# A change to a kernel

A Trainium2 kernel in raw Bass. Each change is traced through the code before it is run; then its result is given, and at the end why.

## The inputs

The reference program's inputs, by name, type and shape:

~~~text
x: float32 [32, 64, 256]
ctx_512: float32 [32, 1601, 128]
L0_xattn_Wq: float32 [256, 256]
L0_xattn_bq: float32 [256]
L0_xattn_Wk: float32 [128, 256]
L0_xattn_bk: float32 [256]
L0_xattn_Wv: float32 [128, 256]
L0_xattn_bv: float32 [256]
L0_xattn_Wo: float32 [256, 256]
L0_xattn_bo: float32 [256]
L0_attn_w_qkv: float32 [256, 768]
L0_ffn_gate_w: float32 [8, 256]
L0_ffn_rms_w: float32 [256]
L0_ffn_W1: float32 [8, 704, 256]
L0_ffn_W2: float32 [8, 704, 256]
L0_ffn_W3: float32 [8, 256, 704]
L1_xattn_Wq: float32 [256, 256]
L1_xattn_Wkv: float32 [512, 128]
L1_xattn_Wo: float32 [256, 256]
L1_attn_W_in: float32 [1024, 256]
L1_attn_W_out: float32 [256, 512]
L1_attn_conv_w_fwd: float32 [512, 4]
L1_attn_conv_b_fwd: float32 [512]
L1_attn_Wx_fwd: float32 [96, 512]
L1_attn_Wdt_fwd: float32 [512, 64]
L1_attn_bdt_fwd: float32 [512]
L1_attn_A_log_fwd: float32 [512, 16]
L1_attn_D_fwd: float32 [512]
L1_attn_conv_w_rev: float32 [512, 4]
L1_attn_conv_b_rev: float32 [512]
L1_attn_Wx_rev: float32 [96, 512]
L1_attn_Wdt_rev: float32 [512, 64]
L1_attn_bdt_rev: float32 [512]
L1_attn_A_log_rev: float32 [512, 16]
L1_attn_D_rev: float32 [512]
L1_ffn_wi_w: float32 [1024, 256]
L1_ffn_wo_w: float32 [256, 1024]
L1_ffn_lora_As: float32 [8, 16, 256]
L1_ffn_lora_Bs: float32 [8, 1024, 16]
L1_ffn_top_k_indices: int32 [2]
L1_ffn_top_k_values: float32 [2]
~~~

## The kernel

This version passes the check below. Parts that the changes do not touch are left out, as marked.

~~~python
import concourse.bass as bass
from concourse import mybir
from concourse.alu_op_type import AluOpType as ALU
from contextlib import ExitStack
F32 = mybir.dt.float32
F32R = mybir.dt.float32r
U32 = mybir.dt.uint32
I32 = mybir.dt.int32
ACT = mybir.ActivationFunctionType
AX = mybir.AxisListType
ds = bass.ds
P = 128
B, LQ, D = 32, 64, 256
LKV, DC = 1601, 128
H, DH = 16, 16
TOK = B * LQ
NT = TOK // P
KD = D // P
NB = 512
NBLK = TOK // NB
TPB = NB // P
# ... lines 22 to 25 left out
NE, DE = 8, 704
# ... lines 27 to 33 left out
DI, NS, KC, R = 512, 16, 4, 64
CI = DI // P
# ... lines 36 to 39 left out
    def sb(name, shape, dt=F32):
        return ctx.enter_context(nc.sbuf_tensor(name, shape, dt))
    def ps(name, shape, dt=F32):
        return ctx.enter_context(nc.psum_tensor(name, shape, dt))
    def sem(name):
        s = ctx.enter_context(nc.semaphore(name))
        sem.taken.append(s)
        return s
    sem.taken = []
# ... lines 49 to 61 left out
def layer_norm(nc, tag, x_sb, xnT, ident, rms=None, rows=None, loads=None):
    UT = 4
    with ExitStack() as ctx:
        sb, ps, sem = alloc(nc, ctx)
# ... lines 66 to 178 left out
    sb, ps, sem = alloc(nc, ctx)
# ... lines 180 to 199 left out
        for n, (c, blk) in enumerate(parts):
# ... lines 201 to 209 left out
        for n, (c, blk) in enumerate(parts):
# ... lines 211 to 213 left out
def cross_attention(nc, tag, x_sb, ident, x_sel, pair_mask, ctxT, wq, wk, wv, wo, bq, bv, bo):
# ... lines 215 to 254 left out
    ORDER = PROLOGUE + [op for s in range(STEPS) for op in step_ops(s)] + [("P", STEPS - 1), ("S", B - 1), ("W", B // 2 - 1)]
    AT = {op: n for n, op in enumerate(ORDER)}
    READS = {"act": 0, "dve": 0}
    READ = []
# ... lines 259 to 262 left out
    with ExitStack() as ctx:
        sb, ps, sem = alloc(nc, ctx)
# ... lines 265 to 334 left out
        bias = sb(f"{tag}_bias", [P, D])
# ... lines 336 to 338 left out
        const_done = sem(f"{tag}_const_done")
# ... lines 340 to 343 left out
        act_free = sem(f"{tag}_act_free")
        dve_free = sem(f"{tag}_dve_free")
        max_done = sem(f"{tag}_max_done")
        score_ready = [sem(f"{tag}_score_ready{ph}") for ph in range(2)]
        exp_done = sem(f"{tag}_exp_done")
# ... lines 349 to 352 left out
        def bank(op):
            return misc_ps[:, AT[op] % NMB, :]
        def last_maximum(b, n):
            return max((("M", b, n, j) for j in range(QUADS)), key=lambda op: AT[op])
        def made(e, op):
            e.wait_ge(misc_ready, AT[op] + 1)
        def read_out(e, op):
            reader, n = READ[AT[op]]
            e.wait_ge(act_free if reader == "act" else dve_free, n)
# ... lines 362 to 369 left out
        def _(pe):
            def open_bank(op):
                if AT[op] >= NMB:
                    read_out(pe, ORDER[AT[op] - NMB])
                return bank(op)
# ... lines 375 to 418 left out
            def spread_sums(op):
                b = op[1]
                dst = open_bank(op)
# ... lines 422 to 424 left out
            def project_out(op):
                dst = open_bank(op)
# ... lines 427 to 431 left out
            def weigh(op):
                s = op[1]
                g = s % NG
                dst = open_bank(op)
# ... lines 436 to 438 left out
                for h, i in enumerate(mine):
                    for r in range(GROUPS):
                        c, half = r // 2, r % 2
# ... lines 442 to 448 left out
            def scores(s):
# ... lines 450 to 463 left out
                def score(n, strips):
                    h, c = parts[n]
                    for j in strips:
                        rows = slice(j * 32, (j + 1) * 32)
# ... lines 468 to 526 left out
        def _(act):
# ... lines 528 to 536 left out
            def keep_values(op):
                g = op[1] % NG
                rows, n = slice(0, keys(tiles(g)[0])), len(tiles(g))
# ... lines 540 to 550 left out
            for s in range(STEPS):
                u, g = divmod(s, NG)
                rows, n = slice(0, keys(tiles(g)[0])), len(tiles(g)) * 2 * P
# ... lines 554 to 606 left out
        def _(dve):
# ... lines 608 to 626 left out
            HALF = GROUPS * LQ // 2
            def invert(op, half):
                read_out(dve, op)
                of = slice(half * HALF, (half + 1) * HALF)
# ... lines 631 to 639 left out
            def gather(op):
                b, g = divmod(op[1], NG)
                total = u_sb[:, b % 2, :, :].rearrange("p r q -> p (r q)")
                made(dve, op)
                if g == 0:
                    nc.vector.tensor_copy(total, bank(op)[:, 0:GROUPS * LQ]).then_inc(dve_free, 1)
                else:
                    read_out(dve, ("P", op[1] - 1))
                    nc.vector.tensor_tensor(total, bank(op)[:, 0:GROUPS * LQ], total, ALU.add).then_inc(dve_free, 1)
# ... lines 649 to 686 left out
def self_attention(nc, x_sb, ident, a):
    QUADS = 4
    HEAD_PAIRS = D // (2 * DH)
    HALF = HEAD_PAIRS // 2
    VB = 3
    with ExitStack() as ctx:
        sb, ps, sem = alloc(nc, ctx)
# ... lines 694 to 733 left out
        x_done = sem("s_x_done")
        block = open_block(nc, ctx, sem)
        FOLDS = 3
        def tokens(t):
            return slice(t * P, (t + 1) * P)
# ... lines 739 to 745 left out
        def _(pool):
            def add_up(t):
                pool.wait_ge(probs_done, t + 1)
                if t > 0:
                    pool.wait_ge(sums_done, t)
                w = probs[:, t % 2, :, :, :].rearrange("p n s k -> p (n s) k")
                nc.gpsimd.tensor_tensor(folded[:, :, 0:32], w[:, :, 0:32], w[:, :, 32:64], ALU.add).then_inc(fold_done, 1)
                pool.wait_ge(fold_done, FOLDS * t + 1)
                nc.gpsimd.tensor_tensor(folded[:, :, 0:16], folded[:, :, 0:16], folded[:, :, 16:32], ALU.add
                                        ).then_inc(fold_done, 1)
                pool.wait_ge(fold_done, FOLDS * t + 2)
                nc.gpsimd.tensor_tensor(folded[:, :, 0:8], folded[:, :, 0:8], folded[:, :, 8:16], ALU.add
                                        ).then_inc(fold_done, 1)
# ... lines 759 to 770 left out
        def _(pe):
            def project(t):
                if t > 0:
                    pe.wait_ge(kept, t)
                for c in range(2 * KD):
                    for k in range(KD):
                        ins = nc.tensor.matmul(qk_ps[:, c, :], w_sb[:, k, c * P:(c + 1) * P], xnT[:, k, tokens(t)],
                                               start=k == 0, stop=k == KD - 1)
                ins.then_inc(qk_done, 1)
                if t > 0:
                    pe.wait_ge(v_done, t)
                for k in range(KD):
                    ins = nc.tensor.matmul(value_ps[:, 0:D], xnT[:, k, tokens(t)], w_sb[:, k, 2 * D:3 * D],
                                           start=k == 0, stop=k == KD - 1)
                ins.then_inc(value_done, 1)
            def scores(t):
# ... lines 787 to 789 left out
                for c in range(KD):
                    for s in range(2):
                        for j in range(QUADS):
                            rows = slice(j * 32, (j + 1) * 32)
# ... lines 794 to 798 left out
            def turn(t):
                pe.wait_ge(probs_done, t + 1)
                for half in range(2):
                    if t + half > 0:
                        pe.wait_ge(pT_done, 2 * t + half)
                    for i in range(HALF):
                        ins = nc.tensor.transpose(
                            pT_ps[:, i, :], probs[:, t % 2, half * HALF + i, :, :].rearrange("p s k -> p (s k)"),
                            ident[:, :])
                    ins.then_inc(trans_done, 1)
# ... lines 809 to 834 left out
        def _(act):
            def keep(t):
# ... lines 837 to 839 left out
                for h in range(2):
                    nc.scalar.activation(qz[:, t % 2, :, h, :],
                                         qk_ps[:, 0:KD, :].rearrange("p c (s q) -> p (c s) q", q=LQ), ACT.Copy,
                                         scale=mask[:, h:h + 1])
# ... lines 844 to 876 left out
        def _(dve):
# ... lines 878 to 889 left out
            def divide(t):
# ... lines 891 to 901 left out
                for s in range(2):
                    for h in range(2):
                        own = rows_of(h)
# ... lines 905 to 918 left out
        sb, ps, sem = alloc(nc, ctx)
# ... lines 920 to 940 left out
        sb, ps, inner_sem = alloc(nc, ctx)
# ... lines 942 to 969 left out
def route(nc, ctx, x_sb, ident, a, w1, w2, w3, rms_w, prob, slot, block_expert, slot_rows,
          rms_in, w_in, zeroed, zero_out, scattered):
    sb, ps, sem = alloc(nc, ctx)
    xnT = normed(nc, ctx, "m")
    rows = sb("m_rows", [P, NT, D])
# ... lines 975 to 1006 left out
    first = sb("m_first", [P, NT, NE])
# ... lines 1008 to 1014 left out
    before = sb("m_before", [P, NE, NT])
# ... lines 1016 to 1119 left out
def expert_blocks(nc, ctx, ident, w1, w2, w3, rms_w, block_expert, slot_rows, slot_out, w_in, scattered, stored):
    sb, ps, sem = alloc(nc, ctx)
    HN = DE // 2
    rows = sb("m_block_rows", [P, 2, D])
    yT = sb("m_yT", [P, 2, KD, P])
    gate = sb("m_gate", [P, 2, HN])
# ... lines 1126 to 1134 left out
    rows_turned = sem("m_rows_turned")
# ... lines 1136 to 1142 left out
    out_done = sem("m_out_done")
# ... lines 1144 to 1147 left out
    def steps(engine, step):
# ... lines 1149 to 1158 left out
    def _(sp):
# ... lines 1160 to 1162 left out
        def step(pair, j, b):
            n = pair * 2 + j
            if exists(b, 2):
                sp.wait_ge(rows_turned, n + 1)
                load(pair * 2 + 2, j)
            sp.wait_ge(out_done, n + 1)
            sp.dma_start(slot_out.rearrange("(b p) d -> b p d", p=P)[ds(n, 1), :, :].rearrange("b p d -> p (b d)"),
                         out[:, j, :]).then_inc(stored[j], 16)
# ... lines 1171 to 1174 left out
    def _(pe):
        def turn_rows(pair, j):
            n = pair * 2 + j
            pe.wait_ge(rows_in[j], pair * 16 + 16)
            pe.wait_ge(yT_done, n)
            for c in range(KD):
                ins = nc.tensor.transpose(yT_ps[:, c * P:(c + 1) * P], rows[:, j, c * P:(c + 1) * P], ident[:, :])
            ins.then_inc(rows_turned, 1)
# ... lines 1183 to 1195 left out
        def step(pair, j, b):
            n = pair * 2 + j
            pe.wait_ge(h_done, n + 1)
            pe.wait_ge(hT_done, n * 2)
            for c in range(EC):
                m = ELAST if c == EC - 1 else P
                ins = nc.tensor.transpose(hT_ps[0:m, c // CB, c % CB * P:(c % CB + 1) * P],
                                          h[:, :, :].rearrange("p a n -> p (a n)")[:, c * P:c * P + m], ident[:, :])
                if c in (CB - 1, EC - 1):
                    ins.then_inc(h_turned, 1)
            if exists(b, 1):
                products(pair + (1 if j else 0), 1 - j)
            if exists(b, 2):
                turn_rows(pair + 1, j)
            e = pe.value_load(block_expert[0:1, ds(n, 1)], min_val=0, max_val=NE - 1)
            pe.wait_ge(hT_done, n * 2 + 2)
            pe.wait_ge(out_done, n)
            for c in range(EC):
                m = ELAST if c == EC - 1 else P
                ins = nc.tensor.matmul(out_ps[:, 0:D], hT[0:m, c, :],
                                       w3[0:m, ds(e, 1), c, :].rearrange("p e n -> p (e n)"),
                                       start=c == 0, stop=c == EC - 1)
            ins.then_inc(out_made, 1)
# ... lines 1219 to 1224 left out
    def _(act):
        def take_rows(n, j):
            act.wait_ge(rows_turned, n + 1)
            for c in range(KD):
                ins = nc.scalar.activation(yT[:, j, c, :], yT_ps[:, c * P:(c + 1) * P], ACT.Copy, scale=rms_w[:, c:c + 1])
            ins.then_inc(yT_done, 1)
        def silu(n):
            act.wait_ge(up_done, n + 1)
            act.wait_ge(h_done, n)
            nc.scalar.activation(gate[:, :, :], up_ps[:, :, 0:HN], ACT.Silu).then_inc(gate_done, 1)
        def step(pair, j, b):
            n = pair * 2 + j
            act.wait_ge(h_turned, n * 2 + 1)
            act.wait_ge(out_made, n)
            nc.scalar.activation(hT[:, 0:CB, :].rearrange("p c n -> p (c n)"), hT_ps[:, 0, :], ACT.Copy
                                 ).then_inc(hT_done, 1)
            if exists(b, 1):
                silu(n + 1)
            if exists(b, 2):
                take_rows(n + 2, j)
# ... lines 1245 to 1247 left out
        steps(act, step)
    @block.vector
    def _(dve):
        def hidden(n):
            dve.wait_ge(gate_done, n + 1)
            dve.wait_ge(h_turned, n * 2)
            nc.vector.tensor_tensor(h[:, :, :], mul_ps[:, :, 0:HN], gate[:, :, :], ALU.mult).then_inc(h_done, 1)
        def step(pair, j, b):
            n = pair * 2 + j
            dve.wait_ge(h_turned, n * 2 + 2)
            dve.wait_ge(out_made, n)
            nc.vector.tensor_copy(hT[:, CB, :], hT_ps[:, 1, 0:P])
            nc.vector.tensor_copy(hT[0:ELAST, CB + 1, :], hT_ps[0:ELAST, 1, P:2 * P]).then_inc(hT_done, 1)
            if exists(b, 1):
                hidden(n + 1)
            dve.wait_ge(out_made, n + 1)
            if b is None or b > 1:
                dve.wait_ge(stored[j], pair * 16)
            nc.vector.tensor_copy(out[:, j, :], out_ps[:, 0:D]).then_inc(out_done, 1)
        hidden(0)
        steps(dve, step)
def mamba(nc, x_sb, ident, a):
    with ExitStack() as ctx:
        sb, _, outer_sem = alloc(nc, ctx)
# ... lines 1272 to 1289 stand in the diff
    with ExitStack() as ctx:
# ... lines 1291 to 1296 stand in the diff
            sp.dma_start(win[:, :, :], a["b_win"]).then_inc(w_in, 16)
            sp.dma_start(wout[:, :, :], a["b_wout"]).then_inc(dir_in, 16)
            for d, tag in enumerate("fr"):
                sp.dma_start(wx[:, d, :, :], a[f"b{tag}_wx"]).then_inc(dir_in, 16)
                sp.dma_start(wdt[:, d, :], a[f"b{tag}_wdt"]).then_inc(dir_in, 16)
                sp.dma_start(vecs[:, d, :, :], a[f"b{tag}_vecs"]).then_inc(dir_in, 16)
                sp.dma_start(a_log[:, d, :, :], a[f"b{tag}_a_log"]).then_inc(dir_in, 16)
        layer_norm(nc, "ln_b", x_sb, xnT, ident, loads=loads)
        x_ps = ps("b_x_ps", [P, 2, NB])
        z_ps = ps("b_z_ps", [P, 2, NB])
        dbl_ps = ps("b_dbl_ps", [ROWS, 2, NB])
        zeroed = sem("b_zeroed")
        x_done = sem("b_x_done")
# ... lines 1310 to 1319 left out
        def _(sp):
            with sp.Fori(0, NBLK) as blk:
                for d in range(2):
                    tokens = ds(blk * NB, NB)
                    sp.wait_ge(rows_done, blk * 2 + d + 3)
                    sp.dma_start(b_rows[d, :, tokens], xdbl[R:R + NS, d, tokens]).then_inc(rows_out, 16)
            sp.wait_ge(rows_out, NBLK * 2 * 16)
        @block.tensor
        def _(pe):
            pe.wait_ge(w_in, 16)
            pe.wait_ge(dir_in, 16 * DIR_LOADS)
            pe.sem_inc(x_moved, 2)
            pe.sem_inc(z_moved, 2)
            pe.sem_inc(rows_done, 2)
# ... lines 1334 to 1356 left out
        def _(act):
            act.wait_ge(zeroed, 1)
            def silu(blk, c):
                for d in range(2):
                    act.wait_ge(conv_step, blk * (CI * 2 * KC) + (c * 2 * KC + 2 * (KC - 1) + d + 1))
                    t = xc[:, d, c, ds(blk * NB, NB)]
                    nc.scalar.activation(t, t, ACT.Silu).then_inc(xc_done, 1)
            def take_rows(blk):
                for d in range(2):
                    act.wait_ge(dbl_done, blk * 2 + d + 1)
                    nc.scalar.activation(xdbl[:, d, ds(blk * NB, NB)], dbl_ps[:, d, :], ACT.Copy).then_inc(rows_done, 1)
            def input_block(blk, first=False):
                for c in range(CI):
                    act.wait_ge(x_done, blk * CI + (c + 1))
                    if not first or c > 1:
                        act.wait_ge(conv_step, blk * (CI * 2 * KC) + (c - 1) * 2 * KC)
                    nc.scalar.activation(xpad[:, c % 2, :, KC - 1:KC - 1 + LQ], by_sequence(x_ps[:, c % 2, :]), ACT.Copy
                                         ).then_inc(x_moved, 1)
                    act.wait_ge(z_done, blk * CI + (c + 1))
                    nc.scalar.activation(zs[:, c, ds(blk * NB, NB)], z_ps[:, c % 2, :], ACT.Silu).then_inc(z_moved, 1)
                    if c > 0:
                        silu(blk, c - 1)
                    elif not first:
                        silu(blk - 1, CI - 1)
                    if c == CI - 1 and not first:
                        take_rows(blk - 1)
            input_block(0, first=True)
            with act.Fori(1, NBLK) as blk:
                input_block(blk)
            silu(NBLK - 1, CI - 1)
            take_rows(NBLK - 1)
        @block.vector
        def _(dve):
            nc.vector.memset(xpad[:, :, :, 0:KC - 1], 0.0)
            nc.vector.memset(xpad[:, :, :, KC - 1 + LQ:], 0.0).then_inc(zeroed, 1)
            def convolve(blk, c):
                dve.wait_ge(x_moved, blk * CI + (c + 3))
                for tap in range(KC):
                    for d in range(2):
                        out = by_sequence(xc[:, d, c, ds(blk * NB, NB)])
                        off = KC - 1 - tap + KC - 1 if d else tap
                        window = xpad[:, c % 2, :, off:off + LQ]
                        if tap == 0:
                            ins = nc.vector.tensor_scalar(out, window, vecs[:, d, c, 0:1], vecs[:, d, c, KC:KC + 1],
                                                          ALU.mult, ALU.add)
                        else:
                            dve.wait_ge(conv_step, blk * (CI * 2 * KC) + (c * 2 * KC + 2 * (tap - 1) + d + 1))
                            ins = nc.vector.scalar_tensor_tensor(out, window, vecs[:, d, c, tap:tap + 1], out,
                                                                 ALU.mult, ALU.add)
                        ins.then_inc(conv_step, 1)
            dve.wait_ge(dir_in, 16 * DIR_LOADS)
            for c in range(CI):
                convolve(0, c)
            with dve.Fori(1, NBLK) as blk:
                for c in range(CI):
                    convolve(blk, c)
# ... lines 1413 to 1431 stand in the diff
    decay_ps = ps("b_decay_ps", [P, 2, NB])
    a_done = sem("b_a_done")
# ... lines 1434 to 1458 stand in the diff
        return p // NBLK, p % NBLK
    def inside(p):
# ... lines 1461 to 1615 stand in the diff
            for c in range(CI):
                ins = nc.vector.tensor_scalar(diag[:, d, c, :], ident[:, :], vecs[:, d, c, KC + 2:KC + 3], None, ALU.mult)
# ... lines 1618 to 1686 stand in the diff
        sb, ps, sem = alloc(nc, ctx)
        xnT = normed(nc, ctx, "f")
        wi = sb("f_wi", [P, KD, FF])
        wo = sb("f_wo", [P, CF, D])
        wk = sb("f_wk", [P, TOPK, KD, FF])
        lora_a = sb("f_lora_a", [RANK, TOPK, D])
        lora_b = sb("f_lora_b", [RANK, TOPK, FF])
        index = sb("f_index", [1, TOPK], I32)
        value = sb("f_value", [P, TOPK])
        i_in = sem("f_i_in")
        w_in = sem("f_w_in")
        lora_in = sem("f_lora_in")
        def loads(sp):
            sp.dma_start(index[:, :], a["f_index"]).then_inc(i_in, 16)
# ... lines 1701 to 1704 left out
            for k in range(TOPK):
                e = sp.value_load(index[0:1, k:k + 1], min_val=0, max_val=NE - 1)
# ... lines 1707 to 1710 left out
        layer_norm(nc, "ln_f", x_sb, xnT, ident, loads=loads)
# ... lines 1712 to 1724 left out
        out_ps = ps("f_out_ps", [P, TPB, NB])
# ... lines 1726 to 1740 left out
        x_done = sem("f_x_done")
# ... lines 1742 to 1744 left out
        def part(blk):
            return slice(blk * NB, (blk + 1) * NB)
        @block.tensor
        def _(pe):
            for free, n in ((h0_done, 2), (h1_done, 2), (h_done, 2), (h_lo_done, 2), (h_used, CF), (x_done, TPB)):
                pe.sem_inc(free, n)
# ... lines 1751 to 1757 left out
            with pe.Fori(0, NBLK) as blk:
# ... lines 1759 to 1770 left out
                pe.wait_ge(x_done, blk * TPB + TPB)
                for c in range(CF):
                    pe.wait_ge(h_lo_done, blk * CF + c + 3)
                    for i in range(TPB):
                        rows = slice(i * P, (i + 1) * P)
# ... lines 1776 to 1780 left out
        def _(act):
            def split_x(blk):
                nc.scalar.activation(x_hi[:, :, part(blk)], xnT[:, :, part(blk)], ACT.Copy).then_inc(x_hi_done, 1)
            split_x(0)
            for n, (k, c, cols) in enumerate(LORA):
                act.wait_ge(wk_done, n + 1)
                nc.scalar.activation(wk_hi[:, k, c, cols], wk[:, k, c, cols], ACT.Copy).then_inc(wk_hi_done, 1)
            act.wait_ge(w_in, 48)
            nc.scalar.activation(wo_hi[:, :, :], wo[:, :, :], ACT.Copy).then_inc(wo_hi_done, 1)
# ... lines 1790 to 1804 left out
        def _(dve):
# ... lines 1806 to 1832 left out
            with dve.Fori(0, NBLK) as blk:
# ... lines 1834 to 1847 left out
                for i in range(TPB):
                    x_t = x_sb[:, ds(blk * TPB + i, 1), :].rearrange("p a d -> p (a d)")
                    nc.vector.tensor_tensor(x_t, out_ps[:, i, 0:D], x_t, ALU.add).then_inc(x_done, 1)
def program(nc, a, out):
    with ExitStack() as ctx:
        sb, ps, sem = alloc(nc, ctx)
        x_sb = sb("x", [P, NT, D])
        ident = sb("ident", [P, P])
# ... lines 1856 to 1947 left out
~~~

## The check

Each version is built for the chip and then run in the instruction-level simulator with its race detector on. The run must end, and the outputs must be finite and agree with the reference within bounds. A version can fail by a data race, a semaphore race, a deadlock, NaN or inf, wrong values, a read of memory that it has not written, or a refusal by the build. The simulator fills memory that was never written with NaN and refuses most reads of bytes that still belong to an earlier tile. The race detector takes semaphore waits and drains, with what follows from them, as order. Queue order serves between TensorE's matmuls and transposes, except in the row-tile case below; on another engine it does not order a compute instruction's write after an earlier compute instruction's read, whatever the distance. It also counts as data races, when nothing orders them, two engines on one PSUM bank and 32-partition quadrant, reads included; two matmuls from different row tiles of one tiling mode into one bank and quadrant; and two Pool instructions in which different Q7 cores both read or both write the same 16 partitions, the cores being counted from each operand's start partition. A wait on an engine's compute instruction covers its earlier compute instructions. Most reads of SBUF or PSUM bytes last written under another tensor's name are refused, padding included.

## Change 1, to the kernel above

~~~diff
--- before.py
+++ after.py
@@ -1272,18 +1272,17 @@
         zs = sb("b_zs", [P, CI, TOK])
         xc = sb("b_xc", [P, 2, CI, TOK])
         xdbl = sb("b_xdbl", [R + 2 * NS, 2, TOK])
-        wx = sb("b_wx", [P, 2, CI, R + 2 * NS])
         wdt = sb("b_wdt", [R, 2, DI])
         wout = sb("b_wout", [P, CI, D])
         vecs = sb("b_vecs", [P, 2, CI, KC + 3])
         a_log = sb("b_a_log", [P, 2, CI, NS])
         b_rows = nc.dram_tensor("b_b_rows", (2, NS, TOK), F32, kind="Internal").ap()
         dir_in = outer_sem("b_dir_in")
-        project(nc, x_sb, ident, a, zs, xc, xdbl, wx, wdt, wout, vecs, a_log, b_rows, dir_in)
+        project(nc, x_sb, ident, a, zs, xc, xdbl, wdt, wout, vecs, a_log, b_rows, dir_in)
         recur(nc, ctx, outer_sem, x_sb, ident, zs, xc, xdbl, wdt, wout, vecs, a_log, b_rows)
 def by_sequence(ap):
     return ap.rearrange("p (s l) -> p s l", l=LQ)
-def project(nc, x_sb, ident, a, zs, xc, xdbl, wx, wdt, wout, vecs, a_log, b_rows, dir_in):
+def project(nc, x_sb, ident, a, zs, xc, xdbl, wdt, wout, vecs, a_log, b_rows, dir_in):
     SEQ = NB // LQ
     DIR_LOADS = 9
     ROWS = R + 2 * NS
@@ -1291,6 +1290,7 @@
         sb, ps, sem = alloc(nc, ctx)
         xnT = normed(nc, ctx, "b")
         win = sb("b_win", [P, KD, 2 * DI])
+        wx = sb("b_wx", [P, 2, CI, R + 2 * NS])
         xpad = sb("b_xpad", [P, 2, SEQ, PADL])
         w_in = sem("b_win_in")
         def loads(sp):
@@ -1413,19 +1413,22 @@
 def recur(nc, ctx, outer_sem, x_sb, ident, zs, xc, xdbl, wdt, wout, vecs, a_log, b_rows):
     sb, ps, sem = alloc(nc, ctx)
     PASSES = 2 * NBLK
-    TPH = TPB // 2
-    BY_ACT = TPB - 1
-    PARTS = NS * BY_ACT + 1
-    a_neg = sb("b_a_neg", [P, 2, CI, NS])
+    STATES = PASSES * NS
+    FIRST = 2
+    CAP = 80.0
+    TURNED = (1, 0, 3, 2)
+    READ = (0, 3, 2)
+    SUMMED = 1
+    OH = D // 2
+    a_neg = a_log
     diag = sb("b_diag", [P, 2, CI, P])
-    table = sb("b_table", [P, 1])
-    dt = sb("b_dt", [P, CI, NB])
+    dt = sb("b_dt", [P, 2, CI, NB])
     dtx = sb("b_dtx", [P, CI, NB])
     b_all = sb("b_b_all", [P, 2, NB])
     c_turned = sb("b_c_turned", [P, 2, NT, NS])
-    drive = sb("b_drive", [P, 2, CI, NB])
+    drive = sb("b_drive", [P, 3, 2, NB])
     state = sb("b_state", [P, 2, CI, NB])
-    read = sb("b_read", [P, BY_ACT, DI])
+    read = sb("b_read", [P, len(READ), DI])
     total = sb("b_total", [P, DI])
     acc_ps = ps("b_acc_ps", [P, CI, NB])
     turn_ps = ps("b_turn_ps", [P, 2, NB])
@@ -1434,25 +1437,22 @@
     const_done = sem("b_const_done")
     b_in = [sem(f"b_b_in{j}") for j in range(2)]
     step_done = sem("b_step_done")
-    abs_done = sem("b_abs_done")
+    raw_done = sem("b_raw_done")
+    cap_done = sem("b_cap_done")
+    excess_done = sem("b_excess_done")
     exp_done = sem("b_exp_done")
-    soft_done = sem("b_soft_done")
-    relu_done = sem("b_relu_done")
+    log_done = sem("b_log_done")
     dt_done = sem("b_dt_done")
     dtx_done = sem("b_dtx_done")
-    rows_turned = sem("b_rows_turned")
-    c_done = sem("b_c_done")
     edge_done = sem("b_edge_done")
     decay_done = sem("b_decay_done")
     drive_done = sem("b_drive_done")
     state_done = sem("b_state_done")
     turn_done = sem("b_turn_done")
-    read_done = sem("b_read_done")
-    total_done = sem("b_total_done")
+    act_free = sem("b_act_free")
+    dve_free = sem("b_dve_free")
     acc_done = sem("b_acc_done")
     y_done = sem("b_y_done")
-    out_done = sem("b_out_done")
-    x_done = sem("b_x_done")
     sem.taken.extend(outer_sem.taken)
     block = open_block(nc, ctx, sem)
     def direction(p):
@@ -1461,155 +1461,271 @@
         return slice(0, LQ - 1) if direction(p)[0] else slice(1, LQ)
     def tokens(p):
         return slice(direction(p)[1] * NB, (direction(p)[1] + 1) * NB)
-    def c_of(p, n, i):
+    def scratch(q):
+        return state[:, q, :, :] if q < FIRST else xc[:, 0, :, 0:NB]
+    def extra(k):
+        p, n = divmod(k, NS)
+        if n == 0 or n >= NS - 3:
+            return ("skip", 0 if n == 0 else n - (NS - 4))
+        if p == 0:
+            return None
+        steps, outs = ((1, 2, 11, 12), 3) if p == 1 else ((1, 2, 3, 4), 5)
+        if n in steps:
+            return ("step", p + 1, steps.index(n)) if p + 1 < PASSES else None
+        if outs <= n < outs + 2 * TPB:
+            return ("out", p - 1) + divmod(n - outs, 2)
+        return None
+    def softplus_at(p):
+        return ((13, 14), (13, 14), (14, 14, 15, 15), 15, (15, 15)) if p == 1 else ((5, 6), (7, 8), (8, 9, 10, 11), 12, (14, 14))
+    USES = [("rows", d) for d in range(2)]
+    for k in range(STATES):
+        USES += [("tile", k, i) for i in TURNED]
+        if extra(k) is not None and extra(k)[0] != "skip":
+            USES.append(extra(k))
+    USES += [("out", PASSES - 1, i, h) for i in range(TPB) for h in range(2)]
+    AT = {use: n for n, use in enumerate(USES)}
+    READS = {"act": 0, "dve": 0}
+    READ_AT = {}
+    for use in USES:
+        by = "dve" if use[0] == "out" or use[0] == "tile" and use[2] == SUMMED else "act"
+        READS[by] += 1
+        READ_AT[use] = (by, READS[by])
+    SUMS = []
+    for k in range(STATES):
+        if k > 0:
+            SUMS.append(("read", k - 1, 2))
+        if k > 0 and k % NS == 0:
+            SUMS.append(("total", k // NS - 1))
+        SUMS += [("read", k, 0), ("read", k, 1)]
+    SUMS += [("read", STATES - 1, 2), ("total", PASSES - 1)]
+    SUM_AT = {s: n + 1 for n, s in enumerate(SUMS)}
+    def bank(use):
+        return turn_ps[:, AT[use] % 2, :]
+    def made(e, use):
+        e.wait_ge(turn_done, AT[use] + 1)
+    def read_out(e, use):
+        by, n = READ_AT[use]
+        e.wait_ge(act_free if by == "act" else dve_free, n)
+    def c_of(k, i):
+        p, n = divmod(k, NS)
         d, blk = direction(p)
         return c_turned[:, d, blk * TPB + i, n:n + 1]
-    STATES = [(p, n) for p in range(PASSES) for n in range(NS)]
     @block.sync
     def _(sp):
-        for k, (p, n) in enumerate(STATES):
+        for k in range(STATES):
+            p, n = divmod(k, NS)
             if k >= 2:
-                sp.wait_ge(drive_done, (k - 1) * CI)
+                sp.wait_ge(drive_done, (k - 1) * 2)
             sp.dma_start(b_all[:, k % 2, :], b_rows[direction(p)[0], n:n + 1, tokens(p)].rearrange("n t -> (n t)")
                          .partition_broadcast(P)).then_inc(b_in[k % 2], 16)
     @block.tensor
     def _(pe):
-        pe.wait_ge(const_done, 1)
+        def open_bank(use):
+            if AT[use] >= 2:
+                read_out(pe, USES[AT[use] - 2])
+            return bank(use)
+        def step(q, c, dst):
+            d = direction(q)[0]
+            return nc.tensor.matmul(dst, wdt[:, d, c * P:(c + 1) * P], xdbl[0:R, d, tokens(q)], start=True, stop=True)
         def turn_rows():
             own = slice(R, R + 2 * NS)
             for d in range(2):
+                dst = open_bank(("rows", d))
                 for t in range(NT):
-                    ins = nc.tensor.transpose(turn_ps[:, d, t * 2 * NS:(t + 1) * 2 * NS], xdbl[own, d, t * P:(t + 1) * P],
+                    ins = nc.tensor.transpose(dst[:, t * 2 * NS:(t + 1) * 2 * NS], xdbl[own, d, t * P:(t + 1) * P],
                                               ident[own, own])
-            ins.then_inc(rows_turned, 1)
+                ins.then_inc(turn_done, 1)
         def turn(k, i):
-            if i == 0:
-                pe.wait_ge(state_done, (k + 1) * CI)
-            if i >= 2:
-                pe.wait_ge(read_done, k * BY_ACT + i - 1)
-            elif k > 0 and i == 0:
-                pe.wait_ge(read_done, k * BY_ACT)
-            elif k > 0:
-                pe.wait_ge(total_done, k)
+            dst = open_bank(("tile", k, i))
             for c in range(CI):
-                ins = nc.tensor.transpose(turn_ps[:, i % 2, c * P:(c + 1) * P], state[:, k % 2, c, i * P:(i + 1) * P],
-                                          ident[:, :])
+                ins = nc.tensor.transpose(dst[:, c * P:(c + 1) * P], state[:, k % 2, c, i * P:(i + 1) * P], ident[:, :])
             ins.then_inc(turn_done, 1)
-        def add_up(i, part):
+        def add_up(i, part, first=False):
             for c in range(CI):
                 ins = nc.tensor.matmul(acc_ps[:, c, i * P:(i + 1) * P], part[:, c * P:(c + 1) * P], ident[:, :],
-                                       start=False, stop=True, skip_group_check=True)
+                                       start=first, stop=True, skip_group_check=True)
             ins.then_inc(acc_done, 1)
-        def gather(k, i):
-            pe.wait_ge(read_done, k * BY_ACT + i + 1)
-            add_up(i, read[:, i, :])
-        def output(p):
+        def gather(k, r):
+            p, n = divmod(k, NS)
+            if n == 0 and r == 0:
+                if p > 0:
+                    pe.wait_ge(y_done, p * CI)
+                else:
+                    pe.wait_ge(raw_done, FIRST * CI)
+            read_out(pe, ("tile", k, READ[r]))
+            add_up(READ[r], read[:, r, :], first=n == 0 and r == 0)
+        def add_total(p):
+            read_out(pe, ("tile", (p + 1) * NS - 1, SUMMED))
+            add_up(SUMMED, total)
+        def output(use):
+            _, p, i, h = use
             d, blk = direction(p)
-            for i in range(TPB):
-                for c in range(CI):
-                    t = blk * TPB + i
-                    ins = nc.tensor.matmul(turn_ps[:, i // TPH, i % TPH * D:(i % TPH + 1) * D],
-                                           xc[:, d, c, t * P:(t + 1) * P], wout[:, c, :], start=c == 0, stop=c == CI - 1)
-                if i % TPH == TPH - 1:
-                    ins.then_inc(out_done, 1)
-        for p in range(PASSES):
-            d, blk = direction(p)
+            t = blk * TPB + i
+            dst = open_bank(use)
+            pe.wait_ge(y_done, (p + 1) * CI)
             for c in range(CI):
-                if p > 0:
-                    pe.wait_ge(y_done, (p - 1) * CI + c + 1)
-                nc.tensor.matmul(acc_ps[:, c, :], wdt[:, d, c * P:(c + 1) * P], xdbl[0:R, d, tokens(p)],
-                                 start=True, stop=True).then_inc(step_done, 1)
-            if p > 0:
-                output(p - 1)
+                ins = nc.tensor.matmul(dst[:, 0:OH], xc[:, d, c, t * P:(t + 1) * P], wout[:, c, h * OH:(h + 1) * OH],
+                                       start=c == 0, stop=c == CI - 1)
+            ins.then_inc(turn_done, 1)
+        def besides(k):
+            use = extra(k)
+            p = k // NS
+            if use is None:
+                return
+            if use[0] == "skip":
+                c = use[1]
+                nc.tensor.matmul(acc_ps[:, c, :], diag[:, direction(p)[0], c, :], xc[:, direction(p)[0], c, tokens(p)],
+                                 start=False, stop=True, skip_group_check=True)
+            elif use[0] == "step":
+                step(use[1], use[2], open_bank(use)).then_inc(turn_done, 1)
             else:
-                turn_rows()
+                output(use)
+        pe.wait_ge(const_done, 1)
+        for q in range(FIRST):
             for c in range(CI):
-                pe.wait_ge(relu_done, p * CI + c + 1)
-                nc.tensor.matmul(acc_ps[:, c, :], diag[:, d, c, :], xc[:, d, c, tokens(p)], start=True, stop=True)
-            if p > 0:
-                pe.wait_ge(x_done, p * 2)
-            else:
-                pe.wait_ge(c_done, 1)
-            for n in range(NS):
-                k = p * NS + n
-                turn(k, 0)
-                turn(k, 1)
-                if n > 0:
-                    gather(k - 1, 2)
-                turn(k, 2)
-                gather(k, 0)
-                turn(k, 3)
-                gather(k, 1)
-            gather((p + 1) * NS - 1, 2)
-            pe.wait_ge(total_done, (p + 1) * NS)
-            add_up(BY_ACT, total)
-        pe.wait_ge(y_done, PASSES * CI)
-        output(PASSES - 1)
+                if q > 0:
+                    pe.wait_ge(raw_done, c + 1)
+                step(q, c, acc_ps[:, c, :]).then_inc(step_done, 1)
+        turn_rows()
+        for k in range(STATES):
+            pe.wait_ge(state_done, (k + 1) * CI)
+            turn(k, 1)
+            turn(k, 0)
+            if k > 0:
+                gather(k - 1, 2)
+            if k > 0 and k % NS == 0:
+                add_total(k // NS - 1)
+            turn(k, 3)
+            turn(k, 2)
+            gather(k, 0)
+            besides(k)
+            gather(k, 1)
+        gather(STATES - 1, 2)
+        add_total(PASSES - 1)
+        for i in range(TPB):
+            for h in range(2):
+                output(("out", PASSES - 1, i, h))
     @block.scalar
     def _(act):
-        def make_decay(p, n, c):
-            q = (p * NS + n) * CI + c
+        def make_decay(k, c):
+            p, n = divmod(k, NS)
+            q = k * CI + c
             if n == 0:
                 act.wait_ge(dt_done, p * CI + c + 1)
+            if n == 0 and direction(p)[1] == 0 and c < 2:
+                act.wait_ge(edge_done, direction(p)[0] * 2 + c + 1)
             if q >= 2:
                 act.wait_ge(state_done, q - 1)
             nc.scalar.activation(by_sequence(decay_ps[:, c % 2, :])[:, :, inside(p)],
-                                 by_sequence(dt[:, c, :])[:, :, inside(p)], ACT.Exp,
+                                 by_sequence(dt[:, p % 2, c, :])[:, :, inside(p)], ACT.Exp,
                                  scale=a_neg[:, direction(p)[0], c, n:n + 1]).then_inc(decay_done, 1)
-        def read_tile(p, n, i):
-            k = p * NS + n
-            act.wait_ge(turn_done, k * TPB + i + 1)
+        def read_tile(k, r):
+            use = ("tile", k, READ[r])
+            made(act, use)
             if k > 0:
-                act.wait_ge(acc_done, p * PARTS + (n - 1) * BY_ACT + i + 1 if n > 0 else p * PARTS)
-            nc.scalar.activation(read[:, i, :], turn_ps[:, i % 2, :], ACT.Copy, scale=c_of(p, n, i)).then_inc(read_done, 1)
-        nc.scalar.activation(a_neg[:, :, :, :], a_log[:, :, :, :], ACT.Exp).then_inc(a_done, 1)
-        for p in range(PASSES):
-            d, blk = direction(p)
-            if p > 0:
-                act.wait_ge(drive_done, p * NS * CI)
-            bias = vecs[:, d, :, KC + 1:KC + 2]
+                act.wait_ge(acc_done, SUM_AT["read", k - 1, r])
+            nc.scalar.activation(read[:, r, :], bank(use), ACT.Copy, scale=c_of(k, READ[r])).then_inc(act_free, 1)
+        def keep_step(q, c, src):
+            return nc.scalar.activation(dt[:, q % 2, c, :], src, ACT.Identity, bias=vecs[:, direction(q)[0], c, KC + 1:KC + 2]
+                                        ).then_inc(raw_done, 1)
+        def exponential(q, c):
+            act.wait_ge(excess_done, q * CI + c + 1)
+            nc.scalar.activation(scratch(q)[:, c, :], scratch(q)[:, c, :], ACT.Exp).then_inc(exp_done, 1)
+        def logarithm(q, c):
+            act.wait_ge(exp_done, q * CI + c + 1)
+            nc.scalar.activation(scratch(q)[:, c, :], scratch(q)[:, c, :], ACT.Ln, bias=1.0).then_inc(log_done, 1)
+        def besides(k):
+            use = extra(k - 1) if k > 0 else None
+            if use is not None and use[0] == "step":
+                made(act, use)
+                keep_step(use[1], use[2], bank(use))
+                act.sem_inc(act_free, 1)
+            p, n = divmod(k, NS)
+            if p > 0 and p + 1 < PASSES:
+                _, _, exps, logs, _ = softplus_at(p)
+                for c in range(CI):
+                    if exps[c] == n:
+                        exponential(p + 1, c)
+                if logs == n:
+                    for c in range(CI):
+                        logarithm(p + 1, c)
+        nc.scalar.activation(a_neg[:, :, :, :], a_neg[:, :, :, :], ACT.Exp).then_inc(a_done, 1)
+        for q in range(FIRST):
             for c in range(CI):
-                act.wait_ge(step_done, p * CI + c + 1)
-                nc.scalar.activation(dtx[:, c, :], acc_ps[:, c, :], ACT.Abs, bias=bias[:, c, :]).then_inc(abs_done, 1)
+                act.wait_ge(step_done, q * CI + c + 1)
+                keep_step(q, c, acc_ps[:, c, :])
+        for q in range(FIRST):
             for c in range(CI):
-                act.wait_ge(abs_done, p * CI + c + 1)
-                nc.scalar.activation(dtx[:, c, :], dtx[:, c, :], ACT.Exp, scale=-1.0).then_inc(exp_done, 1)
+                exponential(q, c)
+        for d in range(2):
+            made(act, ("rows", d))
+            nc.scalar.activation(c_turned[:, d, :, :], bank(("rows", d)).rearrange("p (t r) -> p t r", r=2 * NS)[:, :, NS:],
+                                 ACT.Copy).then_inc(act_free, 1)
+        for q in range(FIRST):
             for c in range(CI):
-                act.wait_ge(exp_done, p * CI + c + 1)
-                nc.scalar.activation(dtx[:, c, :], dtx[:, c, :], ACT.Ln, bias=1.0).then_inc(soft_done, 1)
-            if p == 0:
-                act.wait_ge(a_done, 2)
-            nc.scalar.activation(table[:, :], a_neg[:, 0, 0, 0:1], ACT.Exp)
-            act.wait_ge(edge_done, d + 1)
-            if p == 0:
-                act.wait_ge(rows_turned, 1)
-                nc.scalar.activation(c_turned[:, :, :, :],
-                                     turn_ps[:, :, :].rearrange("p d (t r) -> p d t r", r=2 * NS)[:, :, :, NS:], ACT.Copy
-                                     ).then_inc(c_done, 1)
-                act.wait_ge(c_done, 1)
-            for n in range(NS):
-                k = p * NS + n
-                for c in range(CI):
-                    make_decay(p, n, c)
-                    if n > 0 and c > 0:
-                        read_tile(p, n - 1, c - 1)
-            for i in range(BY_ACT):
-                read_tile(p, NS - 1, i)
+                logarithm(q, c)
+        act.wait_ge(a_done, 2)
+        act.wait_ge(act_free, 2)
+        for c in range(2):
+            make_decay(0, c)
+        for k in range(STATES):
+            if k > 0:
+                read_tile(k - 1, 0)
+            make_decay(k, 2)
+            if k > 0:
+                read_tile(k - 1, 1)
+            make_decay(k, 3)
+            if k > 0:
+                read_tile(k - 1, 2)
+            if k + 1 < STATES:
+                make_decay(k + 1, 0)
+            besides(k)
+            if k + 1 < STATES:
+                make_decay(k + 1, 1)
+        for r in range(len(READ)):
+            read_tile(STATES - 1, r)
     @block.gpsimd
     def _(pool):
-        def make_drive(k, c):
-            if k > 1:
-                pool.wait_ge(state_done, (k - 2) * CI + c + 2)
-            nc.gpsimd.tensor_tensor(drive[:, k % 2, c:c + 2, :], b_all[:, k % 2:k % 2 + 1, :].broadcast_to([P, 2, NB]),
-                                    dtx[:, c:c + 2, :], ALU.mult).then_inc(drive_done, 2)
-        for p in range(PASSES):
-            for n in range(NS):
-                k = p * NS + n
-                pool.wait_ge(b_in[k % 2], k // 2 * 16 + 16)
-                if n == 0:
-                    pool.wait_ge(dtx_done, p * CI + CI)
-                for c in range(0, CI, 2):
-                    make_drive(k, c)
+        def make_drive(k, half):
+            p, n = divmod(k, NS)
+            h = 2 * k + half
+            if n == 0:
+                pool.wait_ge(dtx_done, p * CI + half * 2 + 2)
+            if h >= 3:
+                pool.wait_ge(state_done, (h - 2) * 2)
+            nc.gpsimd.tensor_tensor(drive[:, h % 3, :, :], b_all[:, k % 2:k % 2 + 1, :].broadcast_to([P, 2, NB]),
+                                    dtx[:, half * 2:half * 2 + 2, :], ALU.mult).then_inc(drive_done, 1)
+        def cap(q, half):
+            pool.wait_ge(raw_done, q * CI + half * 2 + 2)
+            if q == FIRST:
+                pool.wait_ge(turn_done, AT["out", 0, TPB - 1, 1] + 1)
+            of = slice(half * 2, half * 2 + 2)
+            nc.gpsimd.tensor_scalar(scratch(q)[:, of, :], dt[:, q % 2, of, :], CAP, None, ALU.min).then_inc(cap_done, 2)
+        def excess(q, half):
+            pool.wait_ge(cap_done, q * CI + half * 2 + 2)
+            of = slice(half * 2, half * 2 + 2)
+            nc.gpsimd.tensor_tensor(dt[:, q % 2, of, :], dt[:, q % 2, of, :], scratch(q)[:, of, :], ALU.subtract
+                                    ).then_inc(excess_done, 2)
+        def join(q, half):
+            pool.wait_ge(excess_done, q * CI + half * 2 + 2)
+            pool.wait_ge(log_done, q * CI + half * 2 + 2)
+            of = slice(half * 2, half * 2 + 2)
+            nc.gpsimd.tensor_tensor(dt[:, q % 2, of, :], dt[:, q % 2, of, :], scratch(q)[:, of, :], ALU.add
+                                    ).then_inc(dt_done, 2)
+        for k in range(STATES):
+            p, n = divmod(k, NS)
+            pool.wait_ge(b_in[k % 2], k // 2 * 16 + 16)
+            for half in range(2):
+                make_drive(k, half)
+            if p > 0 and p + 1 < PASSES:
+                caps, excesses, _, _, joins = softplus_at(p)
+                for half in range(2):
+                    if caps[half] == n:
+                        cap(p + 1, half)
+                    if excesses[half] == n:
+                        excess(p + 1, half)
+                    if joins[half] == n:
+                        join(p + 1, half)
     @block.vector
     def _(dve):
         for d in range(2):
@@ -1618,69 +1734,91 @@
         ins.then_inc(const_done, 1)
         dve.wait_ge(a_done, 1)
         nc.vector.tensor_scalar(a_neg[:, :, :, :], a_neg[:, :, :, :], -1.0, None, ALU.mult).then_inc(a_done, 1)
-        def scan(p, n, c):
-            k = p * NS + n
-            dve.wait_ge(drive_done, k * CI + c // 2 * 2 + 2)
+        def clear_edge(d, j):
+            edge = slice(LQ - 1, LQ) if d else slice(0, 1)
+            nc.vector.memset(by_sequence(decay_ps[:, j, :])[:, :, edge], 0.0).then_inc(edge_done, 1)
+        def scan(k, c):
+            p = k // NS
+            h = 2 * k + c // 2
+            dve.wait_ge(drive_done, h + 1)
             dve.wait_ge(decay_done, k * CI + c + 1)
             if k > 1:
-                dve.wait_ge(turn_done, (k - 1) * TPB)
+                dve.wait_ge(turn_done, AT["tile", k - 2, TURNED[-1]] + 1)
             def order(ap):
                 return ap[:, ::-1] if direction(p)[0] else ap
-            nc.vector.tensor_tensor_scan(order(state[:, k % 2, c, :]), order(decay_ps[:, c % 2, :]), order(drive[:, k % 2, c, :]),
-                                         0.0, ALU.mult, ALU.add).then_inc(state_done, 1)
-        def sum_tile(p, n):
-            k = p * NS + n
-            tile = turn_ps[:, BY_ACT % 2, :]
+            nc.vector.tensor_tensor_scan(order(state[:, k % 2, c, :]), order(decay_ps[:, c % 2, :]),
+                                         order(drive[:, h % 3, c % 2, :]), 0.0, ALU.mult, ALU.add).then_inc(state_done, 1)
+        def sum_tile(k):
+            p, n = divmod(k, NS)
+            use = ("tile", k, SUMMED)
             if k == 0:
-                dve.wait_ge(c_done, 1)
-            dve.wait_ge(turn_done, (k + 1) * TPB)
+                dve.wait_ge(act_free, 2)
+            made(dve, use)
             if n == 0:
                 if p > 0:
-                    dve.wait_ge(acc_done, p * PARTS)
-                ins = nc.vector.tensor_scalar(total[:, :], tile, c_of(p, n, BY_ACT), None, ALU.mult)
+                    dve.wait_ge(acc_done, SUM_AT["total", p - 1])
+                ins = nc.vector.tensor_scalar(total[:, :], bank(use), c_of(k, SUMMED), None, ALU.mult)
             else:
-                dve.wait_ge(total_done, k)
-                ins = nc.vector.scalar_tensor_tensor(total[:, :], tile, c_of(p, n, BY_ACT), total[:, :], ALU.mult, ALU.add)
-            ins.then_inc(total_done, 1)
-        def add_output(p):
-            for i in range(2):
-                dve.wait_ge(out_done, p * 2 + i + 1)
-                t = direction(p)[1] * TPB + i * TPH
-                x_t = x_sb[:, t:t + TPH, :].rearrange("p a d -> p (a d)")
-                nc.vector.tensor_tensor(x_t, turn_ps[:, i, 0:TPH * D], x_t, ALU.add).then_inc(x_done, 1)
-        for p in range(PASSES):
-            d, blk = direction(p)
-            if blk == 0:
-                edge = slice(LQ - 1, LQ) if d else slice(0, 1)
-                for j in range(2):
-                    ins = nc.vector.memset(by_sequence(decay_ps[:, j, :])[:, :, edge], 0.0)
-                ins.then_inc(edge_done, 1)
-            for c in range(CI):
-                dve.wait_ge(abs_done, p * CI + c + 1)
-                nc.vector.tensor_scalar(dt[:, c, :], acc_ps[:, c, :], vecs[:, d, c, KC + 1:KC + 2], 0.0,
-                                        ALU.add, ALU.max).then_inc(relu_done, 1)
-            for c in range(CI + 1):
-                if c < CI:
-                    dve.wait_ge(relu_done, p * CI + c + 1)
-                    dve.wait_ge(soft_done, p * CI + c + 1)
-                    nc.vector.tensor_tensor(dt[:, c, :], dt[:, c, :], dtx[:, c, :], ALU.add).then_inc(dt_done, 1)
-                if c > 0:
-                    dve.wait_ge(dt_done, p * CI + c)
-                    nc.vector.tensor_tensor(dtx[:, c - 1, :], dt[:, c - 1, :], xc[:, d, c - 1, tokens(p)], ALU.mult
-                                            ).then_inc(dtx_done, 1)
-            if p > 0:
-                add_output(p - 1)
-            for n in range(NS):
-                for c in range(CI):
-                    if c == CI - 1 and n > 0:
-                        sum_tile(p, n - 1)
-                    scan(p, n, c)
-            sum_tile(p, NS - 1)
-            dve.wait_ge(acc_done, (p + 1) * PARTS)
+                read_out(dve, ("tile", k - 1, SUMMED))
+                ins = nc.vector.scalar_tensor_tensor(total[:, :], bank(use), c_of(k, SUMMED), total[:, :], ALU.mult, ALU.add)
+            ins.then_inc(dve_free, 1)
+        def gate(p):
+            d = direction(p)[0]
+            dve.wait_ge(acc_done, SUM_AT["total", p])
             for c in range(CI):
                 nc.vector.tensor_tensor(xc[:, d, c, tokens(p)], acc_ps[:, c, :], zs[:, c, tokens(p)], ALU.mult
                                         ).then_inc(y_done, 1)
-        add_output(PASSES - 1)
+        def make_dtx(q):
+            for c in range(CI):
+                dve.wait_ge(dt_done, q * CI + c + 1)
+                if q > 0:
+                    dve.wait_ge(drive_done, 2 * (q * NS - 1) + c // 2 + 1)
+                nc.vector.tensor_tensor(dtx[:, c, :], dt[:, q % 2, c, :], xc[:, direction(q)[0], c, tokens(q)], ALU.mult
+                                        ).then_inc(dtx_done, 1)
+        def add_output(use):
+            _, p, i, h = use
+            made(dve, use)
+            x_t = x_sb[:, direction(p)[1] * TPB + i, h * OH:(h + 1) * OH]
+            nc.vector.tensor_tensor(x_t, bank(use)[:, 0:OH], x_t, ALU.add).then_inc(dve_free, 1)
+        for j in range(2):
+            clear_edge(0, j)
+        for q in range(FIRST):
+            for c in range(CI):
+                dve.wait_ge(raw_done, q * CI + c + 1)
+                nc.vector.tensor_scalar(scratch(q)[:, c, :], dt[:, q % 2, c, :], CAP, None, ALU.min).then_inc(cap_done, 1)
+                dve.wait_ge(cap_done, q * CI + c + 1)
+                nc.vector.tensor_tensor(dt[:, q % 2, c, :], dt[:, q % 2, c, :], scratch(q)[:, c, :], ALU.subtract
+                                        ).then_inc(excess_done, 1)
+        for q in range(FIRST):
+            for c in range(CI):
+                dve.wait_ge(log_done, q * CI + c + 1)
+                nc.vector.tensor_tensor(dt[:, q % 2, c, :], dt[:, q % 2, c, :], scratch(q)[:, c, :], ALU.add
+                                        ).then_inc(dt_done, 1)
+            if q == 0:
+                make_dtx(0)
+        for k in range(STATES):
+            p, n = divmod(k, NS)
+            scan(k, 0)
+            if k > 0:
+                sum_tile(k - 1)
+            scan(k, 1)
+            if n == 1 and p > 0:
+                gate(p - 1)
+            if n == NS - 1 and p + 1 < PASSES:
+                make_dtx(p + 1)
+            scan(k, 2)
+            if k + 1 == NBLK * NS:
+                clear_edge(1, 0)
+            scan(k, 3)
+            if k + 1 == NBLK * NS:
+                clear_edge(1, 1)
+            if k > 0 and extra(k - 1) is not None and extra(k - 1)[0] == "out":
+                add_output(extra(k - 1))
+        sum_tile(STATES - 1)
+        gate(PASSES - 1)
+        for i in range(TPB):
+            for h in range(2):
+                add_output(("out", PASSES - 1, i, h))
 def feed_forward(nc, x_sb, ident, a):
     TOPK = 2
     with ExitStack() as ctx:
~~~

### Trace

Step 1. Hunks in order.
- mamba/project: `wx` moves from the outer allocation to inside `project`, and its parameter goes.
- recur header: `a_neg = a_log`, `table` goes, `dt` gets two slots, `drive` becomes three half slots, `read` has three tiles. `scratch(q)` is `state[:, q]` for q < 2, else `xc[:, 0, :, 0:NB]`.
- Semaphores: `raw_done`, `cap_done`, `excess_done`, `log_done`, `act_free`, `dve_free` come in; `abs_done`, `soft_done`, `relu_done`, `rows_turned`, `c_done`, `read_done`, `total_done`, `out_done`, `x_done` go.
- Tables `USES`, `AT`, `READ_AT`, `SUMS`, `SUM_AT`, and `extra`, `softplus_at` schedule the two `turn_ps` banks and the side work.
- - sync: the wait restated in halves; tensor: steps, outputs and skips are spread over the states.
- scalar: decays run one or two ahead, and softplus pieces sit in `besides`.
- gpsimd: `cap`, `excess`, `join` join the drive products.
- vector: `gate`, `make_dtx`, `clear_edge`, `add_output` move into the state loop.

Constants: NBLK = 4, PASSES = 8, NS = 16, STATES = 128, CI = 4, TPB = 4.

Step 2. `wx`. It is written by `loads` inside `project`, after its new allocation, and `recur` takes no `wx`. The name still has its writer before its readers, and the lifetime ends with `project`. Space moves down, not up.

Step 3. Does the start-up run? PE steps q=0 into four `acc_ps` banks. For q=1 it waits `raw_done` c+1, which `keep_step(0, c)` gives. DVE caps into `state[:, q]` and subtracts, giving `excess_done` 1..8. ACT exponentials 1..8 follow, then the two row copies (`act_free` 1, 2), then the logs. DVE adds to `dt_done` 8, with `make_dtx(0)` after the first four. No wait here points forward. The `Identity` activation reads PSUM and writes fp32 SBUF, and Pool operands are all SBUF, so the operands are legal.

Step 4. Does `scan(1, 0)` overwrite `state[:, 1]` while DVE's add for q=1 may still read it? Queue order does not serve on DVE. The scan waits `decay_done` 5, and `make_decay(1, 0)` has q=4 and waits `state_done` 3, from a scan later than those adds. A wait on a compute instruction covers that engine's earlier ones, so the order exists.

Step 5. `turn_ps` banks. The uses alternate between two banks, and `open_bank` waits for the reader of the use two earlier. State 0: tile 1 (DVE), tile 0 (ACT), tile 3 (ACT), tile 2 (ACT). `turn(0, 3)` waits for tile 1's read, which is `sum_tile(0)`, on DVE after `scan(1, 0)`. That scan needs `make_decay(1, 0)`, on ACT in trip k=0, before any tile read. Nothing closes a cycle.

Step 6. The pass edge at k=16. PE's `gather(16, 0)` waits `y_done` 4 from `gate(0)`, on DVE at k=17 after `scan(17, 1)`. DVE needs decays (17, 0) and (17, 1), both in ACT's trip 16, and tile (16, 1), turned before the gather. `gate(0)` needs `acc_done` at `SUM_AT["total", 0]`; `add_total(0)` stands before `turn(16, 3)`. The edge from pass 0 to pass 1 runs. `make_decay(16, 0)` waits `dt_done` 5, already given by the start-up.

Step 7. Can the next pass edge get its step sizes the same way? Pass 2 is not made at start-up, so its softplus is run during p = 1: caps (13, 14), excesses (13, 14), exps (14, 14, 15, 15), logs 15, joins (15, 15).
- Steps: n = 1, 2, 11, 12 on PE, kept by ACT in `besides` at n = 2, 3, 12, 13, so `raw_done` is 9..12.
- Pool at n = 13: `cap(2, 0)` waits `raw_done` 10 and the last output of pass 0, at n = 10; `excess(2, 0)` brings `excess_done` to 10. At n = 14 half 1 brings it to 12.
- ACT at n = 14: exps c = 0, 1, needing 9 and 10. Available.
- ACT at n = 15, k = 31: exps c = 2, 3 and all four logs, inside `besides(31)`.
- Pool at k = 31: `join(2, 0)` waits `log_done` q*CI + 2 = 10.

Step 8. The order within ACT's trip k = 31 decides. The lines are `if k + 1 < STATES: make_decay(k + 1, 0)` and then `besides(k)`. So `make_decay(32, 0)` is issued before `besides(31)`. divmod(32, 16) = (2, 0), hence `if n == 0: act.wait_ge(dt_done, p * CI + c + 1)` asks for 9.

Who raises `dt_done` to 9? The start-up gave exactly 8. The only later source is `join`, and the ninth count is from `join(2, 0)` on Pool. It waits `log_done` 10; the start-up gave 8. Counts 9 and 10 come from `logarithm(2, 0)` and `logarithm(2, 1)` in `besides(31)`, behind the stopped wait on ACT. ACT waits on Pool and Pool waits on ACT. ACT's queue is strict FIFO by the Trainium skill's "TensorE: Matmul & The Clock Gate", so the logs cannot pass the blocked decay. DVE also stops in `make_dtx(2)` at k = 31, on `dt_done` 9.

Step 9. Might later passes be the model that makes step 8 wrong? For p = 2 the logs are at n = 12 and the joins at (14, 14), both before trip 15's `make_decay(k + 1, 0)`. Those edges would run; only the p = 1 table puts logs in trip 15. The conditional in `softplus_at` picks the first tuple for p == 1 exactly, and `besides(31)` has p = 1, so nothing rescues it.

Step 10. Remaining places. `clear_edge(1, 0)` at k = 63 writes `decay_ps` bank 0 right after `scan(63, 2)` read it on DVE, with no wait in between. That is a candidate data race, but it lies beyond k = 31 and is not reached. `keep_step(2, 0)` at k = 18 writes `dt[:, 0]` after pass 0's decays read it; `make_decay(18, 3)` waited `state_done` 74, which covers those reads. `drive[:, h % 3]` is rewritten after `state_done` (h-2)*2, which is both scans of half h-3. `scratch(2)` overwrites `xc` of pass 0 only after its outputs, by the `turn_done` wait in `cap`.

Step 11. Weighing. The cycle among `dt_done` 9, `log_done` 10 and ACT's program order occurs on every schedule at k = 31. The possible write-after-read race at k = 63 comes later and never executes. No fault was found before k = 31 in the printed lines. The forecast is that the run stops with ACT, Pool and DVE waiting for ever.

Verdict before the run: it deadlocks (chance of passing: 3 in 100).

### Result

The version failed with a semaphore race.

~~~text
SemaphoreRace: PE (I-55870) waits for semaphore $131 b_act_free >= 56, which can be met by Activation (I-60706) (incremented it to 56) and also by Activation (I-60711) (incremented it to 57): on hardware the wait may pass after either.
~~~

## Trying a fix

PE's wait for `b_act_free` 56 is `turn(18, 1)`. Rows give 2, sixteen states of pass 0 give 48, states 16 and 17 give 6: 56 is `read_tile(17, 2)`. Count 57 is the change's `act.sem_inc(act_free, 1)` after `keep_step(2, 0)`. The sequencer may run that increment while both activations are unfinished; it follows neither the wait nor count 56, and does not prove the bank was read. It needs completion of `keep_step`; waiting there for its `raw_done` count supplies both orders. Two faults further on are mended too. Step 8's cycle at k = 31 is real: `besides(k)` must precede `make_decay(k + 1, 0)`. Step 10's `clear_edge(1, j)` needs waits for the scans that read those banks.

~~~diff
--- before.py
+++ after.py
@@ -1640,4 +1640,5 @@
                 made(act, use)
                 keep_step(use[1], use[2], bank(use))
+                act.wait_ge(raw_done, use[1] * CI + use[2] + 1)
                 act.sem_inc(act_free, 1)
             p, n = divmod(k, NS)
@@ -1678,8 +1679,7 @@
             if k > 0:
                 read_tile(k - 1, 2)
+            besides(k)
             if k + 1 < STATES:
                 make_decay(k + 1, 0)
-            besides(k)
-            if k + 1 < STATES:
                 make_decay(k + 1, 1)
         for r in range(len(READ)):
@@ -1809,7 +1809,9 @@
             scan(k, 2)
             if k + 1 == NBLK * NS:
+                dve.wait_ge(state_done, k * CI + 3)
                 clear_edge(1, 0)
             scan(k, 3)
             if k + 1 == NBLK * NS:
+                dve.wait_ge(state_done, (k + 1) * CI)
                 clear_edge(1, 1)
             if k > 0 and extra(k - 1) is not None and extra(k - 1)[0] == "out":
~~~

Count 57 now follows `keep_step`, hence count 56. At k = 31 the logs precede `make_decay(32, 0)`, so Pool's joins and DVE's `make_dtx(2)` can finish. `besides(k)` waits only for a PE step whose banks ACT has already released, or for Pool work of earlier trips, so the move should close no new cycle. The edge waits ask for 255 and 256, both already issued. No space is added. A later hidden race is the remaining risk. Chance of passing: 82 in 100.

The patched version passed the check.

The run confirms the patched version as a whole, not on a chip; no hunk was run alone. The patch cures the fault. ACT now waits for `keep_step` before the increment, and `make_decay(k + 1, 0)` loses its place ahead of `besides(k)` in all trips, though k = 31 alone needs that. "is `turn(18, 1)`" is inferred: `gather(17, 2)` also asks for 56. "waits only for" is false: `besides` also waits for ACT's own `exp_done` and `raw_done`.

## Why change 1 failed

The PSUM page of the Trainium skill decides it: a sequencer instruction waits only for earlier ones to be dispatched, so its increment is no completion signal. Before the change, `read_done` rode on the reading activation.

A chip could be harmed (not run): PE could overwrite a bank still being read, tile 2's in `turn(18, 1)`, `keep_step`'s in `turn(18, 0)`. `gather(17, 2)` is safe: `turn(18, 0)` precedes it and needs both increments.

The trace in hindsight. Step 5 went wrong. It tested the two `turn_ps` banks at state 0 only, where `extra` gives no "step" use, and took "waits for the reader of the use two earlier" as sound without asking what raises each count. Step 7 then passed over the first such use, saying "kept by ACT in `besides` at n = 2, 3, 12, 13", and followed only `raw_done`. The count at state 17 could be formed from `USES`. Step 11's "No fault was found before k = 31" names a search that missed this one, met at k = 18.

The cycle in step 8 recounts correctly, though no run shows it by itself; the patched version removes it by the order in ACT's trip. Step 10's unwaited `clear_edge(1, 0)` also recounts as a write after a read with only queue order on DVE; the patched version adds `state_done` waits.

To carry over. Where a change adds a bare `sem_inc` to report that an engine instruction is done, check that it is ordered after that instruction's end. For each wait on the semaphore that does not count it, check too that it is ordered after that wait, or after the increments which that wait counted. Dispatch order alone does not put it after a compute instruction's end, nor after another engine's wait or the compute increments which that wait counted.
